# A change to a kernel

A Trainium2 kernel in raw Bass. Each change is traced through the code before it is run; then its result is given, and at the end why.

## The inputs

From the reference program:

~~~python
kernel_name = 'mk_recurrent_d1_jaxref_r8_b9789c'
_drawn_inputs = setup_inputs
def setup_inputs(seed: int=0):
    np.random.seed(seed)
    _w = jnp.asarray
    def _L0_attn_setup():
        import jax, jax.numpy as jnp
        import numpy as np
        import math
        B, T, D_IN, D_OUT = (2, 256, 512, 512)
        N_HEADS, N_KV = (32, 8)
        HEAD_DIM = D_OUT // N_HEADS
        GROUP_SIZE = N_HEADS // N_KV
        ROPE_BASE = 500000.0
        CTX = 256
        def _rope_tables(head_dim, base, seq_len):
            inv_freq = 1.0 / base ** (jnp.arange(0, head_dim, 2, dtype=jnp.float32) / head_dim)
            t = jnp.arange(seq_len, dtype=jnp.float32)
            freqs = jnp.einsum('i,j->ij', t, inv_freq)
            return (jnp.cos(freqs), jnp.sin(freqs))
        def _apply_rope(x, cos, sin):
            x1, x2 = jnp.split(x, 2, axis=-1)
            c = cos[None, None]
            s = sin[None, None]
            return jnp.concatenate([x1 * c - x2 * s, x1 * s + x2 * c], axis=-1)
        key = jax.random.key(seed)
        ks = jax.random.split(key, 5)
        scale = 0.02
        return {'x': jax.random.normal(ks[0], (B, T, D_IN), dtype=jnp.float32), 'Wq': jax.random.normal(ks[1], (D_IN, D_OUT), dtype=jnp.float32) * scale, 'Wk': jax.random.normal(ks[2], (D_IN, N_KV * HEAD_DIM), dtype=jnp.float32) * scale, 'Wv': jax.random.normal(ks[3], (D_IN, N_KV * HEAD_DIM), dtype=jnp.float32) * scale, 'Wo': jax.random.normal(ks[4], (D_OUT, D_OUT), dtype=jnp.float32) * scale}
    _L0_attn_in = _L0_attn_setup()
    def _L0_ffn_setup():
        import jax, jax.numpy as jnp
        import numpy as np
        GROUP_SIZE = 128
        THRESHOLD = 0.5
        EPS = 1e-08
        def ternary_quantize_groupwise(w):
            out_f, in_f = w.shape
            num_groups = in_f // GROUP_SIZE
            g = w.reshape(out_f, num_groups, GROUP_SIZE)
            scale = jnp.maximum(jnp.mean(jnp.abs(g), axis=-1, keepdims=True), EPS)
            w_norm = g / scale
            q = jnp.where(w_norm > THRESHOLD, 1.0, jnp.where(w_norm < -THRESHOLD, -1.0, 0.0))
            return (q * scale).reshape(out_f, in_f)
        key = jax.random.key(seed)
        k1, k2 = jax.random.split(key)
        x = jax.random.normal(k1, (2, 256, 512), dtype=jnp.float32)
        weight = jax.random.normal(k2, (512, 512), dtype=jnp.float32)
        return {'x': x, 'weight': weight}
    _L0_ffn_in = _L0_ffn_setup()
    _d = {'L0_attn_x': _L0_attn_in['x'], 'L0_attn_Wq': _L0_attn_in['Wq'], 'L0_attn_Wk': _L0_attn_in['Wk'], 'L0_attn_Wv': _L0_attn_in['Wv'], 'L0_attn_Wo': _L0_attn_in['Wo'], 'L0_ffn_weight': _L0_ffn_in['weight']}
    _x0 = _d['L0_attn_x']
    _d['L0_attn_x'] = jax.random.normal(jax.random.fold_in(jax.random.key(seed), 1), (1, 1024, 512), dtype=_x0.dtype)
    del _x0
    return _d
def setup_inputs(seed=0):
    import zlib
    import numpy as np
    out = dict(_drawn_inputs(seed))
    spreads = {}
    factors = {}
    for name, (base, spread) in spreads.items():
        noise = np.random.default_rng([zlib.crc32(name.encode()), seed]).standard_normal(out[name].shape)
        drawn = base * np.exp(spread * noise) if base else spread * noise
        out[name] = jnp.asarray(drawn.astype(out[name].dtype))
    for name, factor in factors.items():
        out[name] = (out[name] * factor).astype(out[name].dtype)
    return out
~~~

## The kernel

This version passes the check below.

~~~python
from contextlib import ExitStack
import numpy as np
import concourse.bass as bass
from concourse import mybir
F32 = mybir.dt.float32
BF16 = mybir.dt.bfloat16
ALU = mybir.AluOpType
ACT = mybir.ActivationFunctionType
AX = mybir.AxisListType
P = 128
D = 512
DC = D // P
T = 1024
NT = T // P
NH = 32
NG = 8
HG = NH // NG
HD = D // NH
HALF = HD // 2
QK = D + NG * HD
QKV = QK + NG * HD
QKH = NH + NG
NPROD = 6
KS = NPROD * HD
KM = KS + 3
QUANT = 128
NQ = D // QUANT
THRESHOLD = 0.5
SCALE_EPS = 1e-8
LN_EPS = 1e-5
SM_SCALE = 1.0 / float(np.sqrt(HD))
LOWEST = -3.0e38
ROPE_BASE = 500000.0
SPAN = 512 // P
NB = NT // SPAN
Q_SLOT = (0, 0, 0, 1, 1, 2)
K_SLOT = (0, 1, 2, 0, 1, 0)
TURN_BANKS = (0, 5)
EARLY_BANK = 0
Z_BANKS = (5, 1)
PROJ_BANKS = (1, 3)
STACK_BANKS = (6, 7)
SCORE_BANKS = (0, 1, 2)
MAX_BANKS = (3, 4, 7)
ACC_BANK = 5
SMALL_BANK = 6
MERGE_BANK = 3
OUT_BANKS = (4, 7)
PROBS = 3
PAIRS = [(b, kt) for b in range(NB) for kt in range(SPAN * (b + 1))]
def queries(b, kt):
    return min(SPAN, SPAN * (b + 1) - kt) * P
FIXED = 0.12
SCORE_TIME = [queries(*pair) / 512 + FIXED for pair in PAIRS for _ in range(HG)]
GROUP_TIME = sum(SCORE_TIME)
BLOCK_START = [sum(SCORE_TIME[:PAIRS.index((b, 0)) * HG]) for b in range(NB)]
MAX_SHARE = (1.0, 1.05, 1.0, 1.0, 1.0, 1.0, 1.0, 1.0)
ROW_LAG = (3.53, 3.53, 4.53, 4.53, 3.53, 3.53, 4.53, 3.53)
VALUE_LAG = (4, 6, 4, 4, 4, 5, 5, 4, 4, 5, 4, 4)
DRAIN_LAG = 0.05
TURN_LAG = (5.5, 4.5)
SLACK = 0.75
LEAD = GROUP_TIME - BLOCK_START[-1] + ROW_LAG[-1] + SLACK
def score_start(i):
    again, i = divmod(i, len(SCORE_TIME))
    return again * GROUP_TIME + sum(SCORE_TIME[:i])
def max_chunks(s):
    return [(half, j) for half in range(s // SPAN + 1) for j in range(HG)]
def chunks_before(s):
    return sum(len(max_chunks(r)) for r in range(s))
CHUNKS = chunks_before(NT)
def attention_steps():
    steps = []
    cost = {(s, half, j): (min(s + 1 - half * SPAN, SPAN) * P / 0.96 + 70) * MAX_SHARE[s]
            for s in range(NT) for half, j in max_chunks(s)}
    whole, at = sum(cost.values()), 0.0
    for (s, half, j), c in cost.items():
        steps.append((at / whole * GROUP_TIME - LEAD, "max", (s, half, j)))
        at += c
        if (half, j) == max_chunks(s)[-1]:
            steps.append((at / whole * GROUP_TIME - LEAD, "split", (s,)))
            steps.append((at / whole * GROUP_TIME - LEAD + ROW_LAG[s], "row", (s,)))
    for n, (b, kt) in enumerate(PAIRS):
        for j in range(HG):
            steps.append((score_start(n * HG + j), "score", (b, kt, j)))
        if kt >= SPAN * b:
            steps.append((score_start((n + 1) * HG) - 0.01, "mask", (b, kt)))
        at = score_start((n + 1) * HG + VALUE_LAG[n]) - 0.01
        steps.append((at, "value", (b, kt)))
        if kt == SPAN * (b + 1) - 1:
            steps.append((at + DRAIN_LAG, "drain", (b,)))
            steps.append((at + DRAIN_LAG + TURN_LAG[b], "turn", (b,)))
        if b == NB - 1 and kt % SPAN == SPAN - 1:
            steps.append((at + 0.02 - GROUP_TIME, "load", (kt // SPAN,)))
    return sorted(steps, key=lambda x: x[0])
STEPS = attention_steps()
def steps_within(start, stop, spans, more=()):
    found = [(time + GROUP_TIME * dg, dg, kind, args) for dg in spans for time, kind, args in STEPS
             if start <= time + GROUP_TIME * dg < stop]
    found += [(time, 0, kind, args) for time, kind, args in more if start <= time < stop]
    return [x[1:] for x in sorted(found, key=lambda x: x[0])]
def time_of(kind, s):
    return next(time for time, k, args in STEPS if k == kind and args == (s,))
FIRST_TURN = time_of("drain", 0) + 4
PARTS = [(t, 0, DC) for t in range(SPAN)] + [(t, 0, DC - 1) for t in range(SPAN, NT)]
PARTS += [(t, DC - 1, DC) for t in range(SPAN, NT)]
PART_STEP = (2.9, 0.6)
PART_LAG = 3.0
PART_START = [FIRST_TURN + 0.3 + i * PART_STEP[0] for i in range(NT)]
PART_START += [time_of("turn", 1) + 0.3 + i * PART_STEP[1] for i in range(SPAN)]
TAIL = [(FIRST_TURN, "turn", (0,))]
for _k, _at in enumerate(PART_START):
    _next = PART_START[min(_k + 1, len(PARTS) - 1)]
    TAIL += [(_at, "merge", (_k,)), (min(_next, _at + PART_LAG) + 0.05, "finish", (_k,))]
def last_part(t):
    return max(k for k, part in enumerate(PARTS) if part[0] == t)
EARLY_HALVES = ((0, 0), (1, 0), (2, 0), (3, 0), (4, 0), (4, 1), (5, 0), (5, 1), (6, 0))
WITH_PROJECTION = {5: 1, 6: 3, 7: 5}
WITH_LINEAR = {0: 0, 1: 2, 2: 4, 3: 6, 4: 7, 5: 8}
PROJECTION_SLOTS = ((), (0,), (1,), (2,), (3, 4))
LINEAR_SLOTS = ((0,), (1,), (2,), (3,), (4,))
def complete(half):
    return half[0] // SPAN == half[1]
def early_portion(n):
    s, half = EARLY_HALVES[n]
    turned = n >= 2 and complete(EARLY_HALVES[n - 2])
    slots = [[("row", (EARLY_HALVES[n - 2][0],))] if turned else []]
    slots += [[("max", (s, half, j))] for j in range(HG)]
    if complete((s, half)):
        slots[-1].append(("split", (s,)))
    return slots
EARLY = [early_portion(n) for n in range(len(EARLY_HALVES))]
EARLY_STEPS = [step for portion in EARLY for slot in portion for step in slot]
PROLOGUE = [x for x in steps_within(-GROUP_TIME, 0, (0,)) if x[1:] not in EARLY_STEPS]
FIRST_BODY = steps_within(0, GROUP_TIME, (0, 1))
BODY = steps_within(0, GROUP_TIME, (-1, 0, 1))
LAST_BODY = steps_within(0, GROUP_TIME, (-1, 0), TAIL)
del LAST_BODY[max(i for i, step in enumerate(LAST_BODY) if step == (0, "turn", (0,)))]
EPILOGUE = steps_within(GROUP_TIME, 2 * GROUP_TIME, (0,), TAIL)
def issued_before(kind, at, per_group):
    return sum(time + GROUP_TIME * dg < at for dg in (-1, 0, 1) for time, k, _ in STEPS if k == kind) - per_group
def attention(eng, steps):
    def walk(plan, g):
        for dg, kind, args in plan:
            if kind in steps:
                steps[kind](g + dg, *args)
    walk(FIRST_BODY, 0)
    with eng.Fori(1, NG - 1) as g:
        walk(BODY, g)
    walk(LAST_BODY, NG - 1)
    walk(EPILOGUE, NG - 1)
def early(steps, portion, slots=range(HG + 1)):
    if portion is not None:
        for slot in slots:
            for kind, args in EARLY[portion][slot]:
                if kind in steps:
                    steps[kind](0, *args, early=True)
def prologue(steps, linear=None):
    for i, (_, kind, args) in enumerate(PROLOGUE):
        if linear and i in (0, len(PROLOGUE) // 2):
            linear(NT - 2 + (i > 0))
        if kind in steps:
            steps[kind](0, *args)
def wait(eng, sem, value):
    if not isinstance(value, int) or value > 0:
        eng.wait_ge(sem, value)
def pass_waits(eng, sem):
    eng.sem_inc(sem, 1)
def attn_block(ap):
    return bass.AP(ap.tensor, ap.offset, [ap.ap[0], [D, SPAN], [HD, HG], [1, HD]])
def build(nc, x, wq, wk, wv, wo, weight, rope_cos, rope_sin, out):
    with ExitStack() as ctx:
        def sb(name, shape, dt=F32):
            return ctx.enter_context(nc.sbuf_tensor(name, shape, dt))
        def sem(name):
            return ctx.enter_context(nc.semaphore(name))
        x_sb = sb("x_sb", [P, NT, D])
        xn = sb("xn", [P, 2, D])
        xnT = sb("xnT", [P, DC, T])
        w_qkv = sb("w_qkv", [P, DC, QKV])
        probs = sb("probs", [P, PROBS, HG, 512])
        room = probs[:, :, :, :].rearrange("p b h n -> p (b h n)")
        sizes = (DC * D, D, D, QK, QK, QK, QK)
        starts = [sum(sizes[:i]) for i in range(len(sizes))]
        w_lin, w_pos, w_neg, rope_a, rope_b, roped, rest = [room[:, a:a + n] for a, n in zip(starts, sizes)]
        w_lin = w_lin.rearrange("p (c d) -> p c d", c=DC)
        w_linT = sb("w_linT", [P, DC, D])
        w_out = w_linT
        cos_sb = sb("cos_sb", [P, NT, HD])
        sin_sb = sb("sin_sb", [P, NT, HD])
        gate = sb("gate", [P, NT, D])
        qst = sb("qst", [KM, NH * T], BF16)
        kst = sb("kst", [KM, NG * T], BF16)
        v_all = sb("v_all", [P, NG * NT * HD])
        v_grp = sb("v_grp", [P, NT, 2 * HD])
        ident = sb("ident", [P, P])
        ident_b = sb("ident_b", [P, P], BF16)
        causal = sb("causal", [P, SPAN * P])
        stats = sb("stats", [P, NT, 6])
        mean_var = sb("mean_var", [P, NT, 2])
        var_eps = sb("var_eps", [P, NT])
        std = sb("std", [P, NT])
        rstd = sb("rstd", [P, NT])
        q_sum = sb("q_sum", [P, DC * NQ])
        q_scale = sb("q_scale", [P, DC * NQ])
        q_above = sb("q_above", [P, DC * NQ])
        q_below = sb("q_below", [P, DC * NQ])
        parts = sb("parts", [P, 2, QKH, NPROD, HD], BF16)
        seen_early = sb("seen_early", [P, 512])
        tanh_z = sb("tanh_z", [P, 2, D])
        top = sb("top", [P, 2, 2, HG])
        top_rest = sb("top_rest", [P, 2, HG])
        top_parts = sb("top_parts", [P, 2, HG, 3], BF16)
        seen = w_qkv[:, 0:3, 0:D]
        drained = w_qkv[:, 0:2, D:QKV]
        rden = sb("rden", [P, 2, SPAN, HG])
        attn = xnT[:, :, :].rearrange("p c t -> p (c t)")
        attnT = w_qkv[:, 0:2, 0:D]
        gated = w_qkv[:, 2:4, 0:D]
        bank = ctx.enter_context(nc.psum_tensor("bank", [P, 8, 512], F32))
        banks_flat = bank[:, :, :].rearrange("p b n -> p (b n)")
        x_in = [sem(f"x_in{t}") for t in range(NT)]
        wqkv_in, wout_in, wlin_in, rope_in, out_done = map(sem, ("wqkv_in", "wout_in", "wlin_in", "rope_in", "out_done"))
        zeroed, ident_ready, causal_ready, ones_ready = map(sem, ("zeroed", "ident_ready", "causal_ready", "ones_ready"))
        stats_done, mean_done, eps_done, std_done, rstd_done, xn_done = map(
            sem, ("stats_done", "mean_done", "eps_done", "std_done", "rstd_done", "xn_done"))
        quant_step, signs_done, quant_done = map(sem, ("quant_step", "signs_done", "quant_done"))
        turned, turn_copied, qkv_done = map(sem, ("turned", "turn_copied", "qkv_done"))
        rope_done, roped_done, high_done, rest_done, mid_done, low_done = map(
            sem, ("rope_done", "roped_done", "high_done", "rest_done", "mid_done", "low_done"))
        stacked, stack_out_a, stack_out_v = map(sem, ("stacked", "stack_out_a", "stack_out_v"))
        z_done, tanh_done, gate_done = map(sem, ("z_done", "tanh_done", "gate_done"))
        max_scored, max_taken, split_step, row_turned, row_placed = map(
            sem, ("max_scored", "max_taken", "split_step", "row_turned", "row_placed"))
        v_loaded, scored, exp_done, masked, valued, acc_drained, acc_turned, rden_done, divided = map(
            sem, ("v_loaded", "scored", "exp_done", "masked", "valued", "acc_drained", "acc_turned", "rden_done", "divided"))
        pool_passed, dve_passed = sem("pool_passed"), sem("dve_passed")
        merged, merge_copied, projected, gated_done, summed = map(
            sem, ("merged", "merge_copied", "projected", "gated_done", "summed"))
        def q_rows(p1, g, j, s, n=1):
            return qst[0:p1, bass.ds((g * HG + j) * T + s * P, n * P)]
        def k_rows(p1, g, kt, n=1):
            return kst[0:p1, bass.ds(g * T + kt * P, n * P)]
        def tile_no(g, s):
            return g * NT + s
        def pair_no(g, b, kt):
            return g * len(PAIRS) + PAIRS.index((b, kt))
        def chunk_no(g, s, half, j):
            return g * CHUNKS + chunks_before(s) + half * HG + j
        def heads(ap):
            return ap.rearrange("p (h d) -> p h d", d=HD)
        def z_bank(t):
            return Z_BANKS[(t + 1) % 2 if t >= DC else 0]
        def stack_src(n, b):
            flat = bank[0:KS, STACK_BANKS[n % 2], :].bitcast(BF16)
            return flat.rearrange("p (h n) -> p h n", h=8)
        def stack_dst(t, b):
            to, first = (qst, 8 * b) if b < NH // 8 else (kst, 0)
            return to[0:KS, :].rearrange("p (h t) -> p h t", t=T)[:, first:first + 8, t * P:(t + 1) * P]
        block = ctx.enter_context(nc.Block())
        @block.sync
        def _(sp):
            x_rows = x.rearrange("a (t p) d -> p (a t) d", p=P)
            for t in range(2):
                sp.dma_start(x_sb[:, t, :], x_rows[:, t, :]).then_inc(x_in[t], 16)
            sp.dma_start(w_qkv[:, :, 0:D], wq.rearrange("(c p) n -> p c n", p=P)).then_inc(wqkv_in, 16)
            for t in range(2, 4):
                sp.dma_start(x_sb[:, t, :], x_rows[:, t, :]).then_inc(x_in[t], 16)
            sp.dma_start(w_lin[:, :, :], weight.rearrange("(c p) n -> p c n", p=P)).then_inc(wlin_in, 16)
            for t in range(4, NT):
                sp.dma_start(x_sb[:, t, :], x_rows[:, t, :]).then_inc(x_in[t], 16)
            sp.wait_ge(z_done, NT)
            sp.dma_start(w_out[:, :, :], wo.rearrange("(c p) n -> p c n", p=P)).then_inc(wout_in, 16)
            out_rows = out.rearrange("a (t p) d -> p (a t) d", p=P)
            for t in range(NT):
                sp.wait_ge(summed, last_part(t) + 1)
                sp.dma_start(out_rows[:, t, :], x_sb[:, t, :]).then_inc(out_done, 16)
            sp.wait_ge(out_done, 16 * NT)
        @block.gpsimd
        def _(pool):
            pool.memset(v_grp[:, :, HD:2 * HD], 1.0).then_inc(ones_ready, 1)
            for m in (ident, ident_b, causal):
                pool.memset(m[:, :], 0.0).then_inc(zeroed, 1)
            pool.wait_ge(zeroed, 3)
            for m in (ident, ident_b):
                pool.affine_select(out=m[:, :], in_=m[:, :], compare_op=ALU.not_equal, fill=1.0, base=0,
                                   pattern=[[-1, P]], channel_multiplier=1).then_inc(ident_ready, 1)
            last_tile = causal[:, (SPAN - 1) * P:SPAN * P]
            pool.affine_select(out=last_tile, in_=last_tile, compare_op=ALU.is_ge, fill=LOWEST, base=0,
                               pattern=[[-1, P]], channel_multiplier=1).then_inc(causal_ready, 1)
            pool.wait_ge(causal_ready, 1)
            pool.memset(kst[KS:KM, :], 1.0).then_inc(ones_ready, 1)
            pool.wait_ge(ones_ready, 2)
            def quantise(c):
                pool.wait_ge(signs_done, c + 1)
                pool.tensor_tensor(w_lin[:, c, :], w_pos[:, :], w_neg[:, :], ALU.subtract).then_inc(quant_done, 1)
            def split(g, s, early=False):
                n = tile_no(g, s)
                pool.wait_ge(max_taken, chunk_no(g, s, *max_chunks(s)[-1]) + 1)
                wait(pool, row_turned, n - 1)
                pass_waits(pool, pool_passed)
                t0, t1 = top[:, s % 2, s // SPAN, :], top_rest[:, s % 2, :]
                part = [top_parts[:, s % 2, :, i] for i in range(3)]
                pool.tensor_scalar(part[0], t0, -1.0, None, ALU.mult).then_inc(split_step, 1)
                pool.wait_ge(split_step, n * 5 + 1)
                pool.tensor_tensor(t1, t0, part[0], ALU.add).then_inc(split_step, 1)
                pool.wait_ge(split_step, n * 5 + 2)
                pass_waits(pool, pool_passed)
                pool.tensor_scalar(part[1], t1, -1.0, None, ALU.mult).then_inc(split_step, 1)
                pool.wait_ge(split_step, n * 5 + 3)
                pool.tensor_tensor(t1, t1, part[1], ALU.add).then_inc(split_step, 1)
                pool.wait_ge(split_step, n * 5 + 4)
                pass_waits(pool, pool_passed)
                pool.tensor_scalar(part[2], t1, -1.0, None, ALU.mult).then_inc(split_step, 1)
            first = {"split": split}
            for t in range(NT):
                early(first, WITH_PROJECTION.get(t))
                pool.wait_ge(rope_done, t + 1)
                if t >= 1:
                    pool.wait_ge(high_done, t)
                pool.tensor_tensor(roped[:, :], rope_a[:, :], rope_b[:, :], ALU.add).then_inc(roped_done, 1)
                if t < DC:
                    quantise(t)
                early(first, WITH_LINEAR.get(t - DC))
                pool.wait_ge(mid_done, t + 1)
                stk = parts[:, t % 2]
                pool.tensor_tensor(stk[:, 0:NH, 5, :], heads(rest[:, 0:D]), stk[:, 0:NH, 3, :], ALU.subtract)
                pool.tensor_tensor(stk[:, NH:QKH, 2, :], heads(rest[:, D:QK]), stk[:, NH:QKH, 1, :],
                                   ALU.subtract).then_inc(low_done, 1)
            for t in (DC, DC + 1):
                early(first, WITH_LINEAR[t])
            def load(g, half):
                wait(pool, valued, pair_no(g - 1, NB - 1, (half + 1) * SPAN - 1) + 1)
                n = SPAN * HD
                pool.tensor_copy(v_grp[:, half * SPAN:(half + 1) * SPAN, 0:HD],
                                 heads(v_all[:, bass.ds(g * (2 * n) + half * n, n)])).then_inc(v_loaded, 1)
            def mask(g, b, kt):
                n = pair_no(g, b, kt)
                pool.wait_ge(exp_done, (n + 1) * HG)
                pass_waits(pool, pool_passed)
                at = 512 - queries(b, kt)
                p = probs[:, PAIRS.index((b, kt)) % PROBS, :, at:at + P]
                pool.affine_select(out=p, in_=p, compare_op=ALU.is_ge, fill=0.0, base=0,
                                   pattern=[[0, HG], [1, P]], channel_multiplier=-1).then_inc(masked, 1)
            steps = {"split": split, "load": load, "mask": mask}
            pool.wait_ge(rope_done, NT)
            prologue(steps)
            attention(pool, steps)
        @block.scalar
        def _(act):
            for w, lo, hi in ((wk, D, QK), (wv, QK, QKV)):
                act.dma_start(w_qkv[:, :, lo:hi], w.rearrange("(c p) n -> p c n", p=P)).then_inc(wqkv_in, 16)
            for sbuf, dram in ((cos_sb, rope_cos), (sin_sb, rope_sin)):
                act.dma_start(sbuf[:, :, :], dram).then_inc(rope_in, 16)
            def deviation(t):
                act.wait_ge(eps_done, t + 1)
                act.activation(std[:, t:t + 1], var_eps[:, t:t + 1], ACT.Sqrt).then_inc(std_done, 1)
            turn_count = 0
            def turn_out(dst):
                nonlocal turn_count
                act.wait_ge(turned, turn_count + 1)
                src = bank[:, TURN_BANKS[turn_count % 2], :].rearrange("p (c n) -> p c n", c=DC)
                act.activation(dst, src, ACT.Copy).then_inc(turn_copied, 1)
                turn_count += 1
            def x_out(t):
                turn_out(xnT[:, :, t * P:(t + 1) * P])
            def high(t):
                act.wait_ge(roped_done, t + 1)
                if t >= 2:
                    act.wait_ge(stacked, QKH // 8 * (t - 1))
                stk = parts[:, t % 2]
                q, k = heads(roped[:, 0:D]).unsqueeze(2), heads(roped[:, D:QK]).unsqueeze(2)
                act.activation(stk[:, 0:NH, 0:3, :], q.broadcast_to([P, NH, 3, HD]), ACT.Copy)
                act.activation(stk[:, NH:QKH, 0:4:3, :], k.broadcast_to([P, NG, 2, HD]), ACT.Copy)
                act.activation(stk[:, NH:QKH, 5:6, :], k, ACT.Copy).then_inc(high_done, 1)
            def stack_batch_out(t, b):
                n = t * (QKH // 8) + b
                if n % 2 == 0:
                    act.wait_ge(stacked, n + 1)
                    act.activation(stack_dst(t, b), stack_src(n, b), ACT.Copy).then_inc(stack_out_a, 1)
            def stack_out(t, portion, slots):
                for b in range(QKH // 8):
                    if b > 1 or t >= DC - 1:
                        stack_batch_out(t, b)
                    early(first, portion, slots[b])
            def z_tanh(t):
                act.wait_ge(z_done, t + 1)
                if t >= 2:
                    act.wait_ge(gate_done, t - 1)
                act.activation(tanh_z[:, t % 2, :], bank[:, z_bank(t), :], ACT.Tanh, scale=0.5).then_inc(tanh_done, 1)
            def place_rows(g, s, early=False):
                act.wait_ge(row_turned, tile_no(g, s) + 1)
                to = qst[KS:KM, bass.ds(g * (HG * T), HG * T)].rearrange("p (h t) -> p h t", h=HG)
                rows = bank[KS:KM, EARLY_BANK if early else SMALL_BANK, 0:HG * P // 2].bitcast(BF16).rearrange("p (h t) -> p h t", h=HG)
                act.activation(to[:, :, s * P:(s + 1) * P], rows, ACT.Copy).then_inc(row_placed, 1)
            first = {"row": place_rows}
            act.wait_ge(ones_ready, 1)
            act.activation(std[:, NT - 1:NT], v_grp[:, 0, HD:HD + 1], ACT.Sqrt)
            deviation(0)
            deviation(1)
            x_out(0)
            x_out(1)
            deviation(2)
            deviation(3)
            for t in range(NT):
                if t >= 2:
                    stack_out(t - 2, WITH_PROJECTION.get(t), PROJECTION_SLOTS)
                if t == 0:
                    x_out(2)
                if t <= NT - 4:
                    x_out(t + 3)
                if 1 <= t <= DC:
                    turn_out(w_linT[:, :, (t - 1) * P:t * P])
                early(first, WITH_LINEAR.get(t - DC))
                if t + 4 < NT:
                    deviation(t + 4)
                if 1 <= t < DC:
                    stack_batch_out(t - 1, 0)
                    stack_batch_out(t - 1, 1)
                high(t)
                if t >= DC:
                    z_tanh(t - DC)
            for t in (NT - 2, NT - 1):
                stack_out(t, WITH_LINEAR[t - 2], LINEAR_SLOTS)
                z_tanh(t - 2)
            def exponential(g, b, kt, j):
                n, i = pair_no(g, b, kt), PAIRS.index((b, kt))
                act.wait_ge(scored, n * HG + j + 1)
                if j == 0:
                    wait(act, valued, n + 1 - PROBS)
                w = queries(b, kt)
                act.activation(probs[:, i % PROBS, j, 512 - w:512], bank[:, SCORE_BANKS[(i * HG + j) % 3], 0:w],
                               ACT.Exp, scale=SM_SCALE).then_inc(exp_done, 1)
            def drain(g, b):
                act.wait_ge(valued, pair_no(g, b, SPAN * (b + 1) - 1) + 1)
                wait(act, acc_turned, g * NB + b)
                act.activation(drained, bank[:, ACC_BANK, :].rearrange("p (a n) -> p a n", a=2), ACT.Copy).then_inc(acc_drained, 1)
            steps = {"score": exponential, "row": place_rows, "drain": drain}
            prologue(steps, z_tanh)
            attention(act, steps)
        @block.vector
        def _(dve):
            def normalise(t):
                dve.wait_ge(x_in[t], 16)
                dve.bn_stats(stats[:, t, :], x_sb[:, t, :]).then_inc(stats_done, 1)
                dve.wait_ge(stats_done, t + 1)
                dve.bn_aggr(mean_var[:, t, :], stats[:, t, :]).then_inc(mean_done, 1)
                dve.wait_ge(mean_done, t + 1)
                dve.tensor_scalar(var_eps[:, t:t + 1], mean_var[:, t, 1:2], LN_EPS, None, ALU.add).then_inc(eps_done, 1)
                dve.wait_ge(std_done, t + 1)
                dve.reciprocal(rstd[:, t:t + 1], std[:, t:t + 1]).then_inc(rstd_done, 1)
                dve.wait_ge(rstd_done, t + 1)
                if t >= 2:
                    dve.wait_ge(turned, x_turns_before(t - 2) + 1)
                dve.tensor_scalar(xn[:, t % 2, :], x_sb[:, t, :], mean_var[:, t, 0:1], rstd[:, t:t + 1],
                                  ALU.subtract, ALU.mult).then_inc(xn_done, 1)
            def quantise(c):
                if c >= 1:
                    dve.wait_ge(quant_done, c)
                for i in range(NQ):
                    n, cols = c * NQ + i, slice(i * QUANT, (i + 1) * QUANT)
                    dve.tensor_scalar(w_pos[:, cols], w_lin[:, c, cols], q_above[:, n:n + 1], q_scale[:, n:n + 1],
                                      ALU.is_gt, ALU.mult)
                    last = dve.tensor_scalar(w_neg[:, cols], w_lin[:, c, cols], q_below[:, n:n + 1],
                                             q_scale[:, n:n + 1], ALU.is_lt, ALU.mult)
                last.then_inc(signs_done, 1)
            def maximum(g, s, half, j, early=False):
                n, c = tile_no(g, s), chunk_no(g, s, half, j)
                dve.wait_ge(max_scored, c + 1)
                if (half, j) == (0, 0):
                    wait(dve, split_step, (n - 1) * 5)
                i = (chunks_before(s) + half * HG + j) % 3
                b = EARLY_BANK if early else MAX_BANKS[i]
                tiles = s + 1 - half * SPAN
                to = top[:, s % 2, half, j:j + 1]
                if tiles > SPAN:
                    dve.tensor_reduce(to, bank[:, b, :], AX.X, ALU.max).then_inc(max_taken, 1)
                    return
                start = LOWEST
                if half:
                    dve.wait_ge(max_taken, chunk_no(g, s, 0, j) + 1)
                    start = top[:, s % 2, 0, j:j + 1]
                pass_waits(dve, dve_passed)
                w = tiles * P
                to_see = seen_early[:, 0:w] if early else seen[:, i, 0:w]
                dve.tensor_tensor_reduce(to_see, bank[:, b, 0:w], causal[:, SPAN * P - w:], 1.0, start,
                                         ALU.add, ALU.max, to).then_inc(max_taken, 1)
            for t in range(4):
                normalise(t)
            dve.wait_ge(wlin_in, 16)
            dve.tensor_reduce(q_sum[:, :], w_lin[:, :, :].rearrange("p c (n k) -> p (c n) k", k=QUANT), AX.X, ALU.add,
                              apply_absolute_value=True).then_inc(quant_step, 1)
            dve.wait_ge(quant_step, 1)
            dve.tensor_scalar(q_scale[:, :], q_sum[:, :], 1.0 / QUANT, SCALE_EPS, ALU.mult, ALU.max).then_inc(quant_step, 1)
            dve.wait_ge(quant_step, 2)
            dve.tensor_scalar(q_above[:, :], q_scale[:, :], THRESHOLD, None, ALU.mult).then_inc(quant_step, 1)
            dve.tensor_scalar(q_below[:, :], q_scale[:, :], -THRESHOLD, None, ALU.mult).then_inc(quant_step, 1)
            dve.wait_ge(quant_step, 4)
            def rotate(t):
                dve.wait_ge(qkv_done, t + 1)
                b = PROJ_BANKS[t % 2] * 512
                qk = heads(banks_flat[:, b:b + QK])
                a, r = heads(rope_a[:, :]), heads(rope_b[:, :])
                def over_heads(table, lo, hi):
                    return table[:, t, lo:hi].unsqueeze(1).broadcast_to([P, QKH, hi - lo])
                dve.tensor_tensor(a, qk, over_heads(cos_sb, 0, HD), ALU.mult)
                dve.tensor_tensor(r[:, :, 0:HALF], qk[:, :, HALF:HD], over_heads(sin_sb, 0, HALF), ALU.mult)
                dve.tensor_tensor(r[:, :, HALF:HD], qk[:, :, 0:HALF], over_heads(sin_sb, HALF, HD), ALU.mult)
                v = v_all[:, :].rearrange("p (g t d) -> p g t d", g=NG, t=NT)[:, :, t, 0:HD]
                dve.tensor_copy(v, heads(banks_flat[:, b + QK:b + QKV])).then_inc(rope_done, 1)
            def mid(t):
                dve.wait_ge(high_done, t + 1)
                if t >= 1:
                    dve.wait_ge(low_done, t)
                stk = parts[:, t % 2]
                dve.tensor_tensor(heads(rest[:, :]), heads(roped[:, :]), stk[:, :, 0, :], ALU.subtract).then_inc(rest_done, 1)
                dve.wait_ge(rest_done, t + 1)
                q, k = heads(rest[:, 0:D]).unsqueeze(2), heads(rest[:, D:QK]).unsqueeze(2)
                dve.tensor_copy(stk[:, 0:NH, 3:5, :], q.broadcast_to([P, NH, 2, HD]))
                dve.tensor_copy(stk[:, NH:QKH, 1:5:3, :], k.broadcast_to([P, NG, 2, HD])).then_inc(mid_done, 1)
            def stack_batch_out(t, b):
                n = t * (QKH // 8) + b
                if n % 2 == 1:
                    dve.wait_ge(stacked, n + 1)
                    dve.tensor_copy(stack_dst(t, b), stack_src(n, b)).then_inc(stack_out_v, 1)
            def stack_out(t, portion, slots):
                for b in range(QKH // 8):
                    if b > 1 or b == 1 and t >= DC - 1 or t == NT - 1:
                        stack_batch_out(t, b)
                    early(first, portion, slots[b])
            def gating(t):
                dve.wait_ge(tanh_done, t + 1)
                dve.scalar_tensor_tensor(gate[:, t, :], tanh_z[:, t % 2, :], 1.0, bank[:, z_bank(t), :],
                                         ALU.add, ALU.mult).then_inc(gate_done, 1)
            first = {"max": maximum}
            dve.wait_ge(causal_ready, 1)
            dve.wait_ge(rope_in, 32)
            for t in range(NT):
                if t >= 2:
                    stack_out(t - 2, WITH_PROJECTION.get(t), PROJECTION_SLOTS)
                rotate(t)
                if t + 4 < NT:
                    normalise(t + 4)
                if 1 <= t < DC:
                    stack_batch_out(t - 1, 0)
                    stack_batch_out(t - 1, 1)
                if t < DC:
                    quantise(t)
                else:
                    early(first, WITH_LINEAR[t - DC], range(HG))
                    stack_batch_out(t - 1, 0)
                    early(first, WITH_LINEAR[t - DC], (HG,))
                mid(t)
                if t >= DC:
                    gating(t - DC)
            for t in (NT - 2, NT - 1):
                stack_out(t, WITH_LINEAR[t - 2], LINEAR_SLOTS)
                gating(t - 2)
            def divide(g, b):
                n = g * NB + b
                dve.wait_ge(acc_turned, n + 1)
                res = bank[:, SMALL_BANK, :].rearrange("p (t h d) -> p t h d", t=SPAN, h=HG)
                r = rden[:, b, :, :]
                dve.reciprocal(r, res[:, :, :, HD]).then_inc(rden_done, 1)
                dve.wait_ge(rden_done, n + 1)
                to = attn[:, bass.ds(g * (HG * HD) + b * (SPAN * D), (SPAN - 1) * D + HG * HD)]
                to = attn_block(to)
                dve.tensor_tensor(to, res[:, :, :, 0:HD], r.unsqueeze(3).broadcast_to([P, SPAN, HG, HD]),
                                  ALU.mult).then_inc(divided, 1)
            def merge(_, k):
                dve.wait_ge(merged, k + 1)
                if k >= 2:
                    dve.wait_ge(projected, k - 1)
                n = (PARTS[k][2] - PARTS[k][1]) * P
                dve.tensor_copy(attnT[:, k % 2, 0:n], bank[:, MERGE_BANK, 0:n]).then_inc(merge_copied, 1)
            def finish(_, k):
                t, first_chunk, _ = PARTS[k]
                dve.wait_ge(projected, k + 1)
                dve.scalar_tensor_tensor(gated[:, k % 2, :], bank[:, OUT_BANKS[k % 2], :], 0.5, gate[:, t, :],
                                         ALU.mult, ALU.mult).then_inc(gated_done, 1)
                dve.wait_ge(gated_done, k + 1)
                if first_chunk:
                    dve.wait_ge(summed, PARTS.index((t, 0, first_chunk)) + 1)
                dve.tensor_tensor(x_sb[:, t, :], gated[:, k % 2, :], x_sb[:, t, :], ALU.add).then_inc(summed, 1)
            steps = {"max": maximum, "turn": divide, "merge": merge, "finish": finish}
            prologue(steps, gating)
            attention(dve, steps)
        @block.tensor
        def _(pe):
            turn_count = 0
            def turn(src):
                nonlocal turn_count
                wait(pe, turn_copied, turn_count - 1)
                for c in range(DC):
                    last = pe.transpose(bank[:, TURN_BANKS[turn_count % 2], c * P:(c + 1) * P],
                                        src[:, c * P:(c + 1) * P], ident[:, :])
                last.then_inc(turned, 1)
                turn_count += 1
            def x_turn(t):
                pe.wait_ge(xn_done, t + 1)
                turn(xn[:, t % 2, :])
            def project(t, stacks=None):
                pe.wait_ge(turn_copied, x_turns_before(t) + 1)
                if t >= 2:
                    pe.wait_ge(rope_done, t - 1)
                b, portion = PROJ_BANKS[t % 2], WITH_PROJECTION.get(t)
                for lo, hi, dst in ((0, D, b), (D, QKV, b + 1)):
                    for c in range(DC):
                        if stacks is not None and (lo == 0 or c == 0):
                            stack(stacks, c + DC * (lo > 0))
                        last = pe.matmul(bank[:, dst, 0:hi - lo], xnT[:, c, t * P:(t + 1) * P], w_qkv[:, c, lo:hi],
                                         start=(c == 0), stop=(c == DC - 1))
                        if (lo, c) == (D, DC - 1):
                            last.then_inc(qkv_done, 1)
                        if (lo, c) == (0, 0):
                            early(first, WITH_LINEAR.get(t - 1 - DC), (DC,))
                        if lo == 0 and c > 0:
                            early(first, portion, (c - 1,))
                        if lo > 0 and c % 2 == 1:
                            early(first, portion, (DC - 1 + c // 2,))
            def linear(t, stacks=None):
                if t == 0:
                    pe.wait_ge(turn_copied, turn_count)
                if t == DC:
                    pe.wait_ge(rope_done, NT - 1)
                else:
                    wait(pe, gate_done, t if t < DC else t - 1)
                portion = WITH_LINEAR.get(t)
                for c in range(DC):
                    if stacks is not None:
                        stack(stacks, c)
                    last = pe.matmul(bank[:, z_bank(t), :], xnT[:, c, t * P:(t + 1) * P], w_linT[:, c, :],
                                     start=(c == 0), stop=(c == DC - 1))
                    if c == DC - 1:
                        last.then_inc(z_done, 1)
                    if stacks is not None and c == 0:
                        early(first, WITH_LINEAR[t - 1], (DC,))
                    early(first, portion, (c,))
                if stacks is not None:
                    stack(stacks, DC)
            def stack(t, b):
                if b == 0:
                    pe.wait_ge(low_done, t + 1)
                    pe.wait_ge(mid_done, t + 1)
                    pe.wait_ge(high_done, t + 1)
                n = t * (QKH // 8) + b
                wait(pe, stack_out_v if n % 2 else stack_out_a, n // 2)
                dst = bank[0:KS, STACK_BANKS[n % 2], :].bitcast(BF16)
                for i in range(8):
                    last = pe.transpose(dst[:, i * P:(i + 1) * P],
                                        parts[:, t % 2, 8 * b + i].rearrange("p n d -> p (n d)"), ident_b[:, :])
                last.then_inc(stacked, 1)
            chunks_out = rows_out = 0
            def stacks_needed(s):
                n = (s + 1) * (QKH // 8)
                pe.wait_ge(stack_out_a, (n + 1) // 2)
                pe.wait_ge(stack_out_v, n // 2)
            def early_bank_free(chunks):
                pe.wait_ge(turn_copied, TURNS)
                wait(pe, max_taken, chunks)
                wait(pe, row_placed, rows_out)
            def score_for_max(g, s, half, j, early=False):
                nonlocal chunks_out
                c = chunks_before(s) + half * HG + j
                b = EARLY_BANK if early else MAX_BANKS[c % 3]
                if early:
                    stacks_needed(s)
                    early_bank_free(c)
                    chunks_out = c + 1
                else:
                    wait(pe, max_taken, chunk_no(g, s, half, j) - 2)
                n = min(s + 1 - half * SPAN, SPAN)
                pe.matmul(bank[:, b, 0:n * P], q_rows(KS, g, j, s), k_rows(KS, g, half * SPAN, n),
                          start=True, stop=True).then_inc(max_scored, 1)
            def small_bank_free(g, kind, s):
                at = time_of(kind, s)
                rows = g * NT + issued_before("row", at, NT)
                wait(pe, row_placed, min(rows, NG * NT) if isinstance(g, int) else rows)
                wait(pe, divided, g * NB + issued_before("turn", at, NB))
            def turn_rows(g, s, early=False):
                nonlocal rows_out
                n = tile_no(g, s)
                pe.wait_ge(split_step, (n + 1) * 5)
                if early:
                    early_bank_free(chunks_out)
                    rows_out = s + 1
                else:
                    small_bank_free(g, "row", s)
                dst = bank[KS:KM, EARLY_BANK if early else SMALL_BANK, 0:HG * P // 2].bitcast(BF16)
                for j in range(HG):
                    last = pe.transpose(dst[:, j * P:(j + 1) * P], top_parts[:, s % 2, j, :], ident_b[:, :])
                last.then_inc(row_turned, 1)
            first = {"max": score_for_max, "row": turn_rows}
            pe.wait_ge(ident_ready, 2)
            x_turn(0)
            x_turn(1)
            pe.wait_ge(wqkv_in, 48)
            for t in range(NT):
                project(t, t - 2 if t >= 2 else None)
                if t == 0:
                    x_turn(2)
                if t <= NT - 4:
                    x_turn(t + 3)
                if 1 <= t <= DC:
                    pe.wait_ge(quant_done, t)
                    turn(w_lin[:, t - 1, :])
                if t >= DC:
                    linear(t - DC)
            linear(NT - DC, NT - 2)
            linear(NT - DC + 1, NT - 1)
            early(first, WITH_LINEAR[DC + 1], (DC,))
            def score(g, b, kt, j):
                n, i = pair_no(g, b, kt), PAIRS.index((b, kt)) * HG + j
                if kt == 0 and j == 0:
                    pe.wait_ge(row_placed, tile_no(g, SPAN * (b + 1)))
                wait(pe, exp_done, n * HG + j - 2)
                w = queries(b, kt)
                pe.matmul(bank[:, SCORE_BANKS[i % 3], 0:w], k_rows(KM, g, kt),
                          q_rows(KM, g, j, SPAN * (b + 1) - w // P, w // P),
                          start=True, stop=True).then_inc(scored, 1)
            def value(g, b, kt):
                n, i = pair_no(g, b, kt), PAIRS.index((b, kt))
                if kt == 0:
                    wait(pe, acc_drained, g * NB + b)
                if b == kt // SPAN and kt % SPAN == 0:
                    pe.wait_ge(v_loaded, NB * g + b + 1)
                pe.wait_ge(exp_done, (n + 1) * HG)
                if kt >= SPAN * b:
                    pe.wait_ge(masked, g * NT + kt + 1)
                w = queries(b, kt)
                for j in range(HG):
                    last = pe.matmul(bank[j * 2 * HD:(j + 1) * 2 * HD, ACC_BANK, 512 - w:512], v_grp[:, kt, :],
                                     probs[:, i % PROBS, j, 512 - w:512], start=(kt == 0),
                                     stop=(kt == SPAN * (b + 1) - 1))
                last.then_inc(valued, 1)
            def turn_back(g, b):
                pe.wait_ge(acc_drained, g * NB + b + 1)
                small_bank_free(g, "turn", b)
                for i in range(SPAN):
                    last = pe.transpose(bank[:, SMALL_BANK, i * P:(i + 1) * P], drained[:, i // 2, i % 2 * P:(i % 2 + 1) * P],
                                        ident[:, :])
                last.then_inc(acc_turned, 1)
            def merge(_, k):
                t, lo, hi = PARTS[k]
                pe.wait_ge(divided, NG // DC * hi * NB - (hi == DC and t < SPAN))
                pe.wait_ge(max_taken, NG * CHUNKS)
                wait(pe, merge_copied, k)
                for i, c in enumerate(range(lo, hi)):
                    last = pe.transpose(bank[:, MERGE_BANK, i * P:(i + 1) * P],
                                        attn[:, t * D + c * P:t * D + (c + 1) * P], ident[:, :])
                last.then_inc(merged, 1)
            def finish(_, k):
                _, lo, hi = PARTS[k]
                if k == 0:
                    pe.wait_ge(wout_in, 16)
                pe.wait_ge(merge_copied, k + 1)
                wait(pe, gated_done, k - 1)
                for i, c in enumerate(range(lo, hi)):
                    last = pe.matmul(bank[:, OUT_BANKS[k % 2], :], attnT[:, k % 2, i * P:(i + 1) * P], w_out[:, c, :],
                                     start=(c == lo), stop=(c == hi - 1))
                last.then_inc(projected, 1)
            steps = {"max": score_for_max, "row": turn_rows, "score": score, "value": value, "turn": turn_back,
                     "merge": merge, "finish": finish}
            pe.wait_ge(stack_out_a, NT * (QKH // 8) // 2)
            pe.wait_ge(stack_out_v, NT * (QKH // 8) // 2)
            pe.wait_ge(ones_ready, 2)
            prologue(steps, linear)
            pe.wait_ge(gate_done, NT)
            attention(pe, steps)
TURNS = NT + DC
def x_turns_before(t):
    return t + max(0, t - 4)
def rope_tables():
    inv = (1.0 / ROPE_BASE ** (np.arange(0, HD, 2, dtype=np.float32) / np.float32(HD))).astype(np.float32)
    freqs = np.arange(T, dtype=np.float32)[:, None] * inv[None, :]
    cos, sin = np.cos(freqs).astype(np.float32), np.sin(freqs).astype(np.float32)
    def by_tile(a):
        return np.ascontiguousarray(a.reshape(NT, P, HD).transpose(1, 0, 2))
    return by_tile(np.concatenate([cos, cos], 1)), by_tile(np.concatenate([-sin, sin], 1))
_INS = ["L0_attn_x", "L0_attn_Wq", "L0_attn_Wk", "L0_attn_Wv", "L0_attn_Wo", "L0_ffn_weight"]
def kernel(**inputs):
    import concourse.bacc as bacc
    from concourse.bass_utils import run_bass_kernel_spmd
    nc = bacc.Bacc("TRN2", target_bir_lowering=False, num_devices=1)
    arrays = {name: np.ascontiguousarray(inputs[name]) for name in _INS}
    arrays["rope_cos"], arrays["rope_sin"] = rope_tables()
    args = [nc.dram_tensor(name, a.shape, mybir.dt.from_np(a.dtype), kind="ExternalInput").ap()
            for name, a in arrays.items()]
    out = nc.dram_tensor("out", (1, T, D), F32, kind="ExternalOutput").ap()
    build(nc, *args, out)
    got = run_bass_kernel_spmd(nc, [arrays], core_ids=[0])
    return got.results[0]["out"]
~~~

## The check

Each version is built for the chip and then run in the instruction-level simulator with its race detector on. The run must end, and the outputs must be finite and agree with the reference within bounds. A version can fail by a data race, a semaphore race, a deadlock, NaN or inf, wrong values, a read of memory that it has not written, or a refusal by the build. The simulator fills memory that was never written with NaN and refuses most reads of bytes that still belong to an earlier tile.

## Change 1, to the kernel above

~~~diff
--- before.py
+++ after.py
@@ -92,7 +92,15 @@
             steps.append((at + DRAIN_LAG + TURN_LAG[b], "turn", (b,)))
         if b == NB - 1 and kt % SPAN == SPAN - 1:
             steps.append((at + 0.02 - GROUP_TIME, "load", (kt // SPAN,)))
-    return sorted(steps, key=lambda x: x[0])
+    return beside_values(sorted(steps, key=lambda x: x[0]))
+def beside_values(steps):
+    rounds = [at + GROUP_TIME * dg for dg in (-3, -2, -1, 0, 1) for at, kind, _ in steps if kind == "value"]
+    def moved(at, kind, args):
+        if kind == "row":
+            at = min(rounds, key=lambda r: abs(r - ROW_SHIFT - at)) - 0.001
+        return at, kind, args
+    return sorted((moved(*step) for step in steps), key=lambda x: x[0])
+ROW_SHIFT = 0.5
 STEPS = attention_steps()
 def steps_within(start, stop, spans, more=()):
     found = [(time + GROUP_TIME * dg, dg, kind, args) for dg in spans for time, kind, args in STEPS
~~~

### Trace

1. The diff has two hunks of effect.
- `attention_steps` now returns `beside_values(sorted(...))`.
- `beside_values` re-times only the "row" steps: each goes 0.001 before the "value" round nearest to its time plus `ROW_SHIFT = 0.5`. `ROW_SHIFT` is bound before `STEPS = attention_steps()`.

Touched: the order of `turn_rows` (PE, SMALL_BANK 6, partitions 96:99), the order of `place_rows` (ACT), the `row_placed` thresholds from `issued_before`, and `PROLOGUE` and the body lists. No buffer, shape or operand changes.

2. Clock. The pairs cost 4.48, 3.48, 2.48, 1.48, then 5×4.48, 3.48, 2.48, 1.48, so `GROUP_TIME` is 41.76. `BLOCK_START[1]` is 11.92 and `LEAD` is 34.12. Values fall at 7.95, 11.17, 11.91, 16.39, 20.87, 26.47, 30.95, 34.31, 37.79, 40.64, 41.75, 46.23. Old rows: -29.09, -26.48, -22.01, -17.56, -12.60, -5.66, 3.26, 11.17.

3. New rows: row 0 aims at -28.59 and takes round -29.85, giving -29.851. Rows 1 to 5 go to -25.371, -20.891, -15.291, -10.811, -3.971. Row 6 goes to 4.469. Row 7 aims at 11.67; 11.91 is nearer than 11.17, giving 11.909.

4. Does a row precede its split? Splits fall at -32.62, -30.01, -26.54, -22.09, -16.13, -9.19, -1.27, 7.64, each before its row. Closed.

5. Does row 7 precede `pe.wait_ge(row_placed, tile_no(g, SPAN * (b + 1)))` for b=1? That score is at 11.92; the row is at 11.909. Only `value` at 11.91 stands between, and it needs exponentials already queued before the row. Closed.

6. Prologue. Rows 0 to 4 are in `EARLY_STEPS`; row 5 now follows max (6,1,0) at -4.74. The list stays at nine entries, so `linear` still sits at 0 and 4 on every engine that passes it. Row 5 waits for `row_placed` ≥ 8+5-8 = 5, which the early rows meet. Max (6,1,0) uses bank 3, row 5 bank 6. Closed.

7. Do two rows share a round? Row 0 of group g+1 falls at -29.851+41.76 = 11.909, the same round as row 7 of group g. All other rows have rounds of their own. `issued_before` compares with a strict `<`, so this tie has to be followed.

8. `small_bank_free(g+1, "row", 0)` should demand row 7 of g: threshold 8(g+1). With a tie, the dg=-1 image of row 7 is not below row 0's time. The count is 7, minus `per_group` 8, hence -1, and the wait is `row_placed` ≥ 8g+7. That asks for rows 0 to 6 only.

9. Can rounding rescue it? In units of 2^-49, let V be the value time 11.91. `GROUP_TIME` is a multiple of 4, 0.001 is 1.312 modulo 4, and times near -29.85 lie on even units. Modulo 4:
- V=0: row 7 at -1, its image at 0, row 0 at -2.
- V=1: 0, 0, -2.
- V=2: 1, 0, 0.
- V=3: 2, 2, 2.

The image is never below row 0, so row 7 is never counted. For V=3 the bodies keep row 7 first, since the sort is stable and dg=0 is collected before dg=1. For the others row 0 of g+1 comes first.

10. Which V? Adding the sixteen score times left to right in doubles gives 6710363444782036 units; less 0.01 that is 6704733945247823, so V is 3 modulo 4. A compensated `sum` would give ...826, residue 2.

11. Residue 3: PE issues row 7's four transposes into bank 6, partitions 96:99, `row_turned` 8g+8. The next step transposes row 0 of g+1 into the same columns, its parts being ready (split at 9.14). Its waits are `split_step`, `row_placed` ≥ 8g+7 and an older `divided`. None follows the ACT read in `place_rows(g, 7)`. The Trainium skill's page "PSUM — Partial Sum Buffer" says the hardware does not arbitrate a PE write against an ACT read of one bank and quadrant. First trip: `FIRST_BODY`, rows (0,7) and (1,0).

12. Residue 2: PE turns (g+1,0), then waits for `row_placed` ≥ 8g+8 before (g,7); ACT waits for `row_turned` ≥ 8g+9 with 8g+8 reached. That is a hang.

13. Forecast: no rounding passes. The plain summation leads to the unordered overwrite of bank 6 against ACT's read, a data race; a hang is the second possibility, if `sum` compensates.

Verdict before the run: it fails with a data race (chance of passing: 4 in 100).

### Result

The version deadlocked.

~~~text
DeadlockException: Deadlock detected!
simulate(): machine quiescent with 15 timeline(s) still parked — deadlock:
  Core 0: PE waits for ACT, ACT waits for PE.
  The program has branches, so an instruction said to be still to come may never run.
  Core 0: PE is stuck at I-3472 (Matmult, kernel.py:699): row_placed (Sem145) is 7 and must be >= 8. ACT I-955 (Activation, kernel.py:403) would add 1, but ACT is stuck at it; 16 more instructions would add to it.
  Core 0: ACT is stuck at I-955 (Activation, kernel.py:403): row_turned (Sem144) is 8 and must be >= 9. PE I-3475 (Matmult, kernel.py:699) would add 1, but comes 3 instructions after I-3472, where PE is stuck; 15 more instructions would add to it.
  Core 0: SP is stuck at I-65 (DMACopy, kernel.py:285): summed (Sem161) is 0 and must be >= 1. DVE I-2460 (TensorTensor, kernel.py:592) would add 1, but comes 280 instructions after 
~~~

## Trying a fix

Step 12, residue 2, with g = 0: PE's `row_placed` 7 against 8 and ACT's `row_turned` 8 against 9 are its two waits. The repair must order row 7 before the next group's row 0 by more than rounding; `moved` gives all users that order.

~~~diff
--- before.py
+++ after.py
@@ -98,5 +98,5 @@
     def moved(at, kind, args):
         if kind == "row":
-            at = min(rounds, key=lambda r: abs(r - ROW_SHIFT - at)) - 0.001
+            at = min(rounds, key=lambda r: abs(r - ROW_SHIFT - at)) - 0.001 - 0.0001 * args[0]
         return at, kind, args
     return sorted((moved(*step) for step in steps), key=lambda x: x[0])
~~~

Row 7 moves to 11.9083, row 0 of the next group to 11.909, so both engines take row 7 first. `issued_before` then gives 8g+7 and 8g+8, which are the rows already issued. Split 1 at 11.75 waits on Pool for row 7's turn, but nothing PE needs before that turn stands behind it. The remaining risk is another order moved by change 1; the 0.0007 gap dwarfs rounding. Chance of passing: 86 in 100.

The patched version passed the check.

The run confirms that the patched version ends with right values; it was not run on a chip. The patch cures the fault: a gap of 0.0007 puts row 7 before the next row 0, where rounding decided. Every row keeps its value round, so nothing of the change is given up. "residue 2" is more than the first message shows: residues 0 and 1 give the same two waits.

## Why change 1 failed

The rule comes from the code: `tile_no(g, s) + 1` numbers rows in group order, so the schedule must keep that order for the counted waits to hold. Before the change, row 7 at 11.17 stood well ahead of the next group's row 0 at -29.09 + 41.76 = 12.67, so rounding could not matter.

A chip would hang too: these are plain semaphore waits in two in-order instruction streams.

The trace in hindsight. Step 10 chose the wrong branch. It took "left to right in doubles" for `sum(SCORE_TIME[:i])` without establishing how the interpreter's `sum` rounds, and noted itself that a compensated `sum` gives another residue. The deadlock excludes residue 3, where row 7 goes first and no such cycle arises. It does not tell residue 2 from 0 or 1, and no run confirms the 16-digit integers.

Step 11's overwrite of bank 6 is therefore a conditional result that was not run, and step 13 ranked it above the hang without support.

Steps 7, 8 and 12 found the shared round, the threshold 8g+7 and the deadlock. The times in steps 2 to 4 recount correctly. Step 5 closed too early: it said that only `value` stands between row 7 and the score at 11.92, but row 0 of the next group lands at 11.909 as well, and its place beside row 7 decides the outcome.

What the printed code showed without last-bit work is that only rounding orders those two rows. The kind of failure should have stayed open between the race and the hang. The patched version keeps the shared round and orders the two rows in it by 0.0007, which removes the dependence on rounding.

To carry over. When schedule times are snapped to shared points, check the last step of one group against the first of the next after adding the period. If only float rounding separates them, follow both orders through the counted waits and do not rank them on an assumed rounding.
